# A change to a kernel

A Trainium2 kernel in raw Bass. Each change is traced through the code before it is run; then its result is given, and at the end why.

## The inputs

From the reference program:

~~~python
kernel_name = 'mk_audio_tower_d1_tok_audfeat768_r4_da238d'
~~~

The reference program's inputs, by name, type and shape:

~~~text
x: float32 [64, 256, 192]
L0_tok_W_w: float32 [192, 192]
L0_tok_W_b: float32 [192]
L0_tok_b: float32 [192]
L0_tok_V_w: float32 [1, 192]
L0_tok_V_b: float32 [1]
L0_tok_P_w: float32 [192, 192]
L0_tok_P_b: float32 [192]
L0_attn_basis_w: float32 [64, 192]
L0_attn_core: float32 [64, 64]
L0_attn_head_residual: float32 [12, 64, 64]
L0_attn_value_w: float32 [192, 192]
L0_attn_value_b: float32 [192]
L0_ffn_gate_weight: float32 [8, 192]
L0_ffn_gate_bias: float32 [8]
L0_ffn_w1: float32 [8, 128, 192]
L0_ffn_w2: float32 [8, 192, 128]
L0_ffn_w3: float32 [8, 128, 192]
L0_ffn_sw1: float32 [128, 192]
L0_ffn_sw2: float32 [192, 128]
L0_ffn_sw3: float32 [128, 192]
~~~

## The kernel

This version passes the check below. Parts that the changes do not touch are left out, as marked.

~~~python
import numpy as np
import concourse.bass as bass
from concourse import mybir
from contextlib import ExitStack
F32 = mybir.dt.float32
F16 = mybir.dt.float16
I32 = mybir.dt.int32
ALU = mybir.AluOpType
ACT = mybir.ActivationFunctionType
AX = mybir.AxisListType
B, S, D = 64, 256, 192
PL, STRIDE = 4, 2
P = (S - PL) // STRIDE + 1
NH, R = 12, 64
HD = D // NH
HV = HD + 1
U = 4
NU = NH // U
UW = U * P
NP = NH // 2
QW = NP * P
E, TOPK, G = 8, 2, 4
I = 128
NE = E + 1
CUT = D + 1 - 128
# ... lines 26 to 32 stand in the diff
HEADS_MADE, AMAX_SPREAD, ATTN_SPLIT, HEADS_SPLIT = 1, 2, 3, 4
LOADS = {3: "w2", 4: "w3", 6: "w1"}
CHUNKS = {7: ("w2", 0), 8: ("w2", 1), 9: ("w2", 2), 10: ("w3", 0), 11: ("w3", 1), 12: ("w3", 2),
          13: ("w1", 0), 14: ("w1", 1), 15: ("w1", 2)}
FFN_MAX, FFN_ROW, FFN_TOP, FFN_ALL, FFN_SCALES = 16, 17, 18, 19, 20
HI_SPLITS = {21 + m: ("w2", m) for m in range(5)}
HI_SPLITS.update({26 + m: ("w3", m) for m in range(12)})
HI_SPLITS.update({38 + m: ("w1", m) for m in range(12)})
LO_SPLITS = {23 + m: ("w2", m) for m in range(5)}
LO_SPLITS.update({28 + m + m // 4 * 4: ("w3", m) for m in range(8)})
LO_SPLITS.update({40 + m: ("w1", m) for m in range(8)})
OVERWRITES = {18: (5, 5), 27: (17, 13), 45: (29, 21)}
def on(n):
    return 0 <= n < B
# ... lines 47 to 49 left out
    for it in range(LAST):
# ... lines 51 to 53 left out
def audio_tower(nc, x, x_t, w_tok, b_tok, v_tok, vb_tok, p_tok, attn_w, attn_vb, core, head_res,
                gate_w, gate_b, w1, w3, w2, eye, out):
    with ExitStack() as ctx:
        def sb(name, shape, dt=F32):
            return ctx.enter_context(nc.sbuf_tensor(name, shape, dt))
# ... lines 59 to 69 left out
        eye16 = sb("eye16", [128, 128], F16)
# ... lines 71 to 82 left out
        stage = sb("stage", [128, 64 * 53])
# ... lines 84 to 104 left out
        eps = sb("eps", [128, 1])
        minus_half = sb("minus_half", [128, 1])
# ... lines 107 to 118 left out
        mv = sb("mv", [P, 2, 2, 2])
# ... lines 120 to 127 left out
        z2T_flat = sb("z2T", [128, B * 3 * P], F16)
        z2T = z2T_flat[:].rearrange("p (b c n) -> p b c n", b=B, c=3)
        lat_a = sb("lat_a", [128, RING, P], F16)
        lat_b = sb("lat_b", [128, RING, P], F16)
        lat_d = sb("lat_d", [128, 2, 2 * P], F16)
        q_pair = sb("q_pair", [128, 2, QW], F16)
        q_lows = sb("q_lows", [128, 2, QW], F16)
        vals = sb("vals", [P, 2, NH, HV])
        q_a = sb("q_a", [128, RING, NH * P], F16)
# ... lines 137 to 146 stand in the diff
        FW = 3 * NE * I
        end = B * 3 * P // 2
        w1_raw, w3_raw = (late[:, end - m * FW:end - (m - 1) * FW].rearrange("p (a n) -> p a n", a=3) for m in (1, 2))
        w2_raw = late[:, end - 2 * FW - NE * D:end - 2 * FW].rearrange("p (e d) -> p e d", e=NE)
        ffn = {"w1": (W1, w1_raw, w1_hi, w1_lo), "w3": (W3, w3_raw, w3_hi, w3_lo)}
# ... lines 152 to 169 left out
        q_bank, max_bank, s_bank, ctx_bank = (bank(n) for n in ("q_bank", "max_b", "s_bank", "ctx_b"))
        banks = [tok_bank, pool_bank, lat_bank, s_bank, q_bank, max_bank, ctx_bank, turn_bank]
        att_ps = turn_bank[0:P, 0:NU * 128].rearrange("p (h d) -> p h d", d=32)
        lat16 = lat_bank[:, :].bitcast(F16)
        turn16 = turn_bank[:, :].bitcast(F16)
        s = {n: sem(n) for n in (
            "tok_params", "attn_params", "head_params", "w1_params", "w3_params", "w2_params",
# ... lines 177 to 183 stand in the diff
            "tanh_done", "win_exp", "pooledT_copied", "h_copied", "xn1", "z1T_copied", "lat_hi", "q_hi",
            "exp_done", "maxT_copied", "ctxT_copied", "xn2", "z2_hi", "z2T_copied",
            "score_done", "win_max_done", "win_z_done", "win_r_done", "stats1", "mv1", "lat_lo", "val_done",
# ... lines 187 to 193 stand in the diff
        block = ctx.enter_context(nc.Block())
        @block.sync
        def _(sp):
            def load_tokens(n):
                if on(n):
                    if n >= 2:
                        sp.wait_ge(s["tok_psum"], n - 1)
                    sp.dma_start(xT[0:KT, n % 2, :, :],
                                 x_t[n, :, :].rearrange("(t p) q -> p t q", t=2)
                                 ).then_inc(s[f"xT_in{n % 2}"], 16)
            def load_frames(n):
                if on(n):
                    if n >= 2:
                        sp.wait_ge(s["half_done"], n - 1)
                    sp.dma_start(wins[:, n % 2, :, :].rearrange("p l d -> p (l d)"),
                                 windows(x)[n, :, :]).then_inc(s[f"wins_in{n % 2}"], 16)
            def shift_scores(n):
# ... lines 211 to 220 stand in the diff
                    for r in (0, R):
                        for c in (0, 1):
                            sp.dma_start(q_a[r:r + R, n % RING, c * QW:(c + 1) * QW],
                                         q_pair[c * R:(c + 1) * R, n % 2, :]).then_inc(s[f"spread{n % RING}"], 16)
            def spread_lo(n):
                if on(n):
                    sp.wait_ge(s["q_lo"], NU * (n + 1))
                    for c in (0, 1):
                        sp.dma_start(q_b[0:R, n % RING, c * QW:(c + 1) * QW],
                                     q_lows[c * R:(c + 1) * R, n % 2, :]).then_inc(s[f"spread{n % RING}"], 16)
            def spread_max(n):
                if on(n):
                    sp.wait_ge(s["maxT_copied"], n + 1)
                    sp.dma_start(q_b[R:R + 2, n % RING, :].rearrange("r (h n) -> r h n", h=NH),
                                 max_hlT[:, n % 2, :]).then_inc(s[f"max_rows{n % RING}"], 16)
            for dst, src in ((w_tok_s[:], w_tok), (b_tok_s[96:128, :], b_tok)):
                sp.dma_start(dst, src).then_inc(s["tok_params"], 16)
            load_tokens(0)
            for dst, src in ((v_tok_s[:], v_tok), (vb_s[:], vb_tok), (eye_s[:], eye)):
                sp.dma_start(dst, src).then_inc(s["tok_params"], 16)
            load_frames(0)
            sp.dma_start(head_raw, head_res).then_inc(s["head_params"], 16)
            sp.dma_start(core_raw, core).then_inc(s["head_params"], 16)
            load_tokens(1)
            for dst, src in ((attn_raw, attn_w), (gate_raw[:], gate_w)):
                sp.dma_start(dst, src).then_inc(s["attn_params"], 16)
            sp.dma_start(p_tok_s[:], p_tok).then_inc(s["attn_params"], 16)
            for dst, src in ((value_b[:], attn_vb), (gate_bias[:], gate_b)):
# ... lines 249 to 263 stand in the diff
                                 ).then_inc(s["ffn_rows"], 16)
                if it == FFN_ALL:
                    sp.wait_ge(s["ffn_top"], 1)
                    sp.dma_start(amax_all[:, W1:NSC], amax_top_ffn[:].unsqueeze(1).to_broadcast([1, 128, 3])
                                 ).then_inc(s["ffn_all"], 16)
            walk(step)
            def copy_last_block(k):
                if k < 2 * NG:
                    g = k % NG
                    if k < NG:
                        sp.wait_ge(s["z2T_copied"], TB * (g + 1))
                    if k >= 3:
                        sp.wait_ge(s["h3_psum"], k - 2 if k < NG + 3 else NG + E * (k - NG - 2))
# ... lines 277 to 288 left out
            for g in range(NG - 1):
                sp.wait_ge(s["acc_done"], E * (g + 1) + NG)
                store(TB * g, TB)
                copy_last_block(NG + 3 + g)
            for half_ in range(2):
                sp.wait_ge(s["last_acc"], half_ + 1)
                store(B - TB + 2 * half_, 2)
            sp.wait_ge(s["stored"], 2 * 16 * (NG + 1))
        @block.gpsimd
        def _(pool):
# ... lines 299 to 305 stand in the diff
            def weigh(n):
                if on(n):
# ... lines 308 to 312 left out
            def halve(n):
# ... lines 314 to 319 left out
            def pool_up(n):
# ... lines 321 to 328 left out
            def variance(n):
# ... lines 330 to 335 left out
            def power_of(n):
# ... lines 337 to 345 left out
            def first_shift(n):
                if on(n):
                    pool.wait_ge(s["rstd_done"], n + 1)
                    pool.tensor_scalar(shift[:, n % 2, 0:1], mv[:, n % 2, 0, 0:1], rstd[:, n % 2, 0:1], -1.0,
                                       ALU.mult, ALU.mult).then_inc(s["shift1"], 1)
            def second_shift(n):
                if LAG <= n < B + LAG:
                    pool.wait_ge(s["rstd_done"], n + 1)
                    pool.tensor_scalar(shift[:, n % 2, 1:2], mv[:, n % 2, 1, 0:1], rstd[:, n % 2, 1:2], -1.0,
                                       ALU.mult, ALU.mult).then_inc(s["shift2"], 1)
            def first_hi(n):
                if on(n):
                    pool.wait_ge(s["xn1"], n + 1)
                    if n >= 2:
                        pool.wait_ge(s["z1T_psum"], n - 1)
                    pool.tensor_copy(z1[:, n % 2, 0:D], xn1[:, n % 2, :]).then_inc(s["z1_hi"], 1)
            def first_lo(n):
                if on(n):
# ... lines 364 to 369 stand in the diff
                    pool.wait_ge(s["z2_hi"], n + 1)
                    pool.tensor_tensor(z2[:, n % 2, D:2 * D], xn2[:, n % 2, :], z2[:, n % 2, 0:D],
                                       ALU.subtract).then_inc(s["z2_done"], 1)
            def inner_los(n, half_):
                for m in range(2):
# ... lines 375 to 377 left out
                    part = slice(m * HALF, (m + 1) * HALF)
                    pool.tensor_tensor(inner_lo[:, half_, part], inner[:, half_, part], inner_hi[:, half_, part],
# ... lines 380 to 394 stand in the diff
                    if name == "w2":
                        part = slice(2 * m, min(2 * m + 2, NE))
                        pool.tensor_scalar(w2_hi[:, part, :], w2_raw[:, part, :], inverse[:, W2:W2 + 1], None,
                                           ALU.mult).then_inc(s["ffn_hi"], 1)
                    else:
                        (c, raw, hi, lo), tile = ffn[name], m // 4
                        cols = slice(m % 4 * FW // 12, (m % 4 + 1) * FW // 12)
                        pool.tensor_scalar(hi[:, tile, cols], raw[:, tile, cols], inverse[:, c:c + 1], None,
# ... lines 403 to 410 stand in the diff
                for e in range(n):
# ... lines 412 to 418 stand in the diff
            def tanh(n):
                if on(n):
                    act.wait_ge(s["tok_psum"], n + 1)
                    act.activation(tok_bank[:, 0:2 * D], tok_bank[:, 0:2 * D], ACT.Tanh).then_inc(s["tanh_done"], 1)
            def window_exp(n):
# ... lines 424 to 430 left out
            def copy_pooledT(n):
# ... lines 432 to 437 left out
            def copy_h(n):
                if on(n):
                    act.wait_ge(s["h_psum"], n + 1)
                    act.wait_ge(s["win_r_done"], n + 1)
                    act.activation(res[:, n, :], pool_bank[0:P, 0:D], ACT.Copy,
                                   scale=win_r[:, n % 2, :]).then_inc(s["h_copied"], 1)
            def first_norm(n):
# ... lines 445 to 450 left out
            def copy_z1T(n):
# ... lines 452 to 458 left out
            def latent_low_rows(n):
                if on(n):
                    act.wait_ge(s["lat_psum"], n + 1)
                    if n >= 2:
                        act.wait_ge(s["max_psum"], NU * (n - 1))
                    act.activation(lat_d[R:128, n % 2, P:2 * P], lat_bank[R:128, 0:P], ACT.Copy)
            def latent_high_rows(n):
                if on(n):
                    act.activation(lat_d[0:R, n % 2, 0:P], lat_bank[0:R, 0:P], ACT.Copy)
            def latent_again(n):
                if on(n):
                    if n >= RING:
                        act.wait_ge(s["s_psum"], NU * (n - RING + 1))
                    act.activation(lat_a[0:R, n % RING, :], lat_bank[0:R, 0:P], ACT.Copy).then_inc(s["lat_hi"], 1)
            def query_hi(u, n):
                if on(n):
                    act.wait_ge(s["q_psum"], NU * n + u + 1)
                    if n >= 2 and u == 0:
                        act.wait_ge(s[f"spread{(n - 2) % RING}"], 16 * 6 * ((n - 2) // RING + 1))
                    act.activation(q_pair[:, n % 2, u * 2 * P:(u + 1) * 2 * P], q_bank[:, 0:2 * P],
                                   ACT.Copy).then_inc(s["q_hi"], 1)
            def copy_maxT(n):
                if on(n):
                    act.wait_ge(s["maxT_psum"], n + 1)
                    if n >= 2:
                        act.wait_ge(s[f"max_rows{(n - 2) % RING}"], 16 * ((n - 2) // RING + 1))
                    act.activation(max_hlT[:, n % 2, :], lat16[0:2 * NH, 0:P], ACT.Copy).then_inc(s["maxT_copied"], 1)
            def exps(u, n):
                if on(n):
# ... lines 488 to 500 stand in the diff
            def second_norm(n):
                if on(n):
                    act.wait_ge(s["shift2"], n + 1)
                    if n >= 2:
                        act.wait_ge(s["z2_done"], n - 1)
# ... lines 506 to 514 left out
            def copy_z2T(n):
                if on(n):
# ... lines 517 to 520 left out
                    act.activation(z2T[:, n, :, :], turn16[:, 0:384].rearrange("p (c n) -> p c n", c=3)[:, :, 0:P],
                                   ACT.Copy).then_inc(s["z2T_copied"], 1)
# ... lines 523 to 528 left out
            def inner_his(n, half_):
                for m in range(2):
                    act.wait_ge(s["inner_done"], 2 * n + m + 1)
                    if n >= 2 and m == 0:
                        act.wait_ge(s["y_psum"], n - 1)
                    part = slice(m * HALF, (m + 1) * HALF)
# ... lines 535 to 560 stand in the diff
                elif part == "w3":
                    act.dma_start(w3_raw, w3.rearrange("p (a n) -> p a n", a=3)).then_inc(s["w3_params"], 16)
                elif part == "w1":
                    act.dma_start(w1_raw, w1.rearrange("p (a n) -> p a n", a=3)).then_inc(s["w1_params"], 16)
# ... lines 565 to 572 left out
            act.wait_ge(s["logits_copied"], B)
# ... lines 574 to 578 left out
        def _(dve):
# ... lines 580 to 663 left out
            def split_lo(name, m):
                before = {"w2": 0, "w3": 5, "w1": 17}[name]
                last = m + 4 if name == "w3" and m >= 4 else m
# ... lines 667 to 677 left out
            def score_token(c, n):
# ... lines 679 to 688 left out
            def window_max(n):
                if on(n):
                    dve.wait_ge(s[f"shifted{n % 2}"], 16 * (n // 2 + 1))
                    dve.tensor_reduce(win_top[:, n % 2, :], score[0:P, n % 2, :], AX.X, ALU.max,
                                      negate=True).then_inc(s["win_max_done"], 1)
            def window_sum(n):
# ... lines 695 to 700 left out
            def window_recip(n):
                if on(n):
                    dve.wait_ge(s["win_z_done"], n + 1)
                    if n >= 2:
                        dve.wait_ge(s["h_copied"], n - 1)
                    dve.reciprocal(win_r[:, n % 2, :], pooled[:, n % 2, D:D + 1]).then_inc(s["win_r_done"], 1)
            def first_stats(n):
                if on(n):
                    dve.wait_ge(s["h_copied"], n + 1)
                    if n >= 1:
                        dve.wait_ge(s["mv1"], n)
                    dve.bn_stats(stats[:, 0, :], res[:, n, :]).then_inc(s["stats1"], 1)
            def first_mean(n):
                if on(n):
                    dve.wait_ge(s["stats1"], n + 1)
                    if n >= 2:
                        dve.wait_ge(s["shift1"], n - 1)
                    dve.bn_aggr(mv[:, n % 2, 0, :], stats[:, 0, :]).then_inc(s["mv1"], 1)
            def latent_lo(n):
                if on(n):
                    dve.wait_ge(s["lat_hi"], n + 1)
                    dve.tensor_tensor(lat_a[R:128, n % RING, :], lat_bank[R:128, 0:P], lat_d[R:128, n % 2, P:2 * P],
                                      ALU.subtract).then_inc(s["lat_lo"], 1)
            def value_copy(n):
# ... lines 725 to 731 stand in the diff
                        ALU.mult, ALU.add).then_inc(s["val_done"], 1)
            def query_lo(u, n):
                if on(n):
                    dve.wait_ge(s["q_hi"], NU * n + u + 1)
                    cols = slice(u * 2 * P, (u + 1) * 2 * P)
                    dve.tensor_tensor(q_lows[:, n % 2, cols], q_bank[:, 0:2 * P], q_pair[:, n % 2, cols],
                                      ALU.subtract).then_inc(s["q_lo"], 1)
            def maxima(u, n):
                if on(n):
                    dve.wait_ge(s["max_psum"], NU * n + u + 1)
                    dve.tensor_reduce(row_max[:, n % 2, :].rearrange("p (a q) -> p q a", a=2)[:, 2 * u:2 * u + 2, :],
                                      max_bank[0:P, 0:UW].rearrange("p (q a m) -> p q a m", q=2, a=2),
                                      AX.X, ALU.max).then_inc(s["max_done"], 1)
            def max_hi(n):
# ... lines 746 to 751 left out
            def max_lo(n):
                if on(n):
                    dve.wait_ge(s["max_hi"], n + 1)
                    dve.scalar_tensor_tensor(max_hl[:, n % 2, NH:2 * NH], row_max[:, n % 2, :], -1.0 / SHIFT,
                                             max_hl[:, n % 2, 0:NH], ALU.mult, ALU.subtract
                                             ).then_inc(s["max_hl_done"], 1)
# ... lines 758 to 761 left out
            def attention_scale(n):
                if on(n):
                    dve.wait_ge(s["recip_done"], n + 1)
                    dve.tensor_tensor(att_ps[:, :, 0:HD], att_ps[:, :, 0:HD],
                                      recip[:].unsqueeze(2).to_broadcast([P, NH, HD]),
                                      ALU.mult).then_inc(s["att_done"], 1)
            def residual(n):
                if on(n):
                    dve.wait_ge(s["att_done"], n + 1)
                    row = res[:, n, :].rearrange("p (h d) -> p h d", d=HD)
                    dve.tensor_tensor(row, att_ps[:, :, 0:HD], row, ALU.add).then_inc(s["res_done"], 1)
            def second_stats(n):
                if on(n):
                    dve.wait_ge(s["res_done"], n + 1)
                    if n >= 1:
                        dve.wait_ge(s["mv2"], n)
                    dve.bn_stats(stats[:, 1, :], res[:, n, :]).then_inc(s["stats2"], 1)
            def second_mean(n):
                if on(n):
                    dve.wait_ge(s["stats2"], n + 1)
                    if n + LAG >= LAG + 2:
                        dve.wait_ge(s["shift2"], n - 1)
                    dve.bn_aggr(mv[:, (n + LAG) % 2, 1, :], stats[:, 1, :]).then_inc(s["mv2"], 1)
            def gate_logits(n):
                if on(n):
                    dve.wait_ge(s["logit_psum"], n + 1)
                    dve.tensor_reduce(logits[:, n, :], turn_bank[0:P, 0:2 * E].rearrange("p (c e) -> p e c", c=2),
                                      AX.X, ALU.add).then_inc(s["logits_copied"], 1)
# ... lines 790 to 796 left out
            def accumulate(n, g, e, half_):
# ... lines 798 to 800 left out
                for b in range(TB):
                    y = banks[4 + 2 * half_ + b // 2][0:P, (b % 2) * 256:(b % 2) * 256 + D]
                    r = res[:, TB * g + b, :]
                    weight = down_scale[0:P, :] if e == E else choice[:, TB * g + b, e:e + 1]
                    ins = dve.scalar_tensor_tensor(r, y, weight, r, ALU.mult, ALU.add)
                    if n == NE * NG - 1 and b % 2:
                        ins.then_inc(s["last_acc"], 1)
# ... lines 808 to 836 stand in the diff
                    measure_attn()
                    spread_amax()
# ... lines 839 to 842 left out
                if it in CHUNKS:
                    measure(*CHUNKS[it])
                if it == FFN_MAX:
                    join_amax()
                if it == FFN_TOP:
                    top_amax()
                if it == FFN_SCALES:
                    scale_ffn()
                if it in LO_SPLITS:
                    split_lo(*LO_SPLITS[it])
                if it == B + 11:
# ... lines 854 to 861 stand in the diff
                steps[0] += 1
                ins.then_inc(s["gate_step"], 1)
# ... lines 864 to 868 left out
            def of_group(values):
                return (values.rearrange("p b g -> p (b g)").unsqueeze(2).to_broadcast([P, B * G, E // G]))
            def gate_part(m):
# ... lines 872 to 893 left out
                elif m < 5 + E:
                    compare(rank, masked, comp, E, m - 5)
                elif m == 5 + E:
                    then(dve.scalar_tensor_tensor(masked, rank, TOPK - 0.5, sig, ALU.is_lt, ALU.mult))
                    then(dve.tensor_reduce(norm[:, :, 0], masked, AX.X, ALU.add))
                elif m == 6 + E:
                    then(dve.tensor_scalar(norm, norm, 1e-6, None, ALU.add))
                    then(dve.reciprocal(norm, norm))
# ... lines 902 to 907 stand in the diff
                accumulate(n, n, E, n % 2)
                gate_part(n)
            def experts(g, last=False):
                for e in range(E):
                    n = NG + E * g + e
                    if not (last and e == E - 1):
                        inners(n + 1, 1 - e % 2)
                    accumulate(n, g, e, e % 2)
# ... lines 916 to 918 left out
        def _(pe):
            def mm(out_, lhsT, rhs, start=True, stop=True):
                return pe.matmul(out_, lhsT, rhs, start=start, stop=stop)
            def split_product(out_, left, right):
                terms = [(0, 0), (1, 0), (2, 0), (0, 1), (1, 1)]
                for m, (tile, lo) in enumerate(terms):
                    last = mm(out_, left(tile, lo), right(tile, lo), start=(m == 0), stop=(m == len(terms) - 1))
                return last
            def norm_transposes(dst16, z, par):
                for c in range(3):
                    last = pe.transpose(dst16[:, c * 128:c * 128 + P], z[:, par, c * 128:(c + 1) * 128],
                                        eye16[0:P, 0:P])
                return last
            def token_layer(c, n):
                if on(n):
# ... lines 934 to 940 left out
                    for tile, k in enumerate((KT, KT + 1)):
                        last = mm(tok_bank[:, c * D:(c + 1) * D], xT[0:k, n % 2, tile, c * 128:(c + 1) * 128],
                                  w_tok_s[0:k, tile, :], start=(tile == 0), stop=(tile == 1))
                    if c == 1:
                        last.then_inc(s["tok_psum"], 1)
            def bank_free(*readers):
                for done, n in readers:
                    if on(n):
# ... lines 949 to 955 stand in the diff
                mm(s_bank[:, 128:132], ones_row[:], amax_diag[:]).then_inc(s["amax_psum"], 1)
            def pooled_transposes(n, *readers):
                if on(n):
# ... lines 959 to 961 left out
                    for tile, at in enumerate((0, CUT)):
                        last = pe.transpose(pool_bank[:, tile * P:(tile + 1) * P], pooled[:, n % 2, at:at + 128],
                                            eye_s[0:P, 0:P])
                    last.then_inc(s["pooledT_psum"], 1)
            def pooled_layer(n, *readers):
                if on(n):
# ... lines 968 to 971 left out
                    for tile in range(2):
                        last = mm(pool_bank[0:P, 0:D], pooledT[:, n % 2, tile * P:(tile + 1) * P], p_tok_s[:, tile, :],
                                  start=(tile == 0), stop=(tile == 1))
                    last.then_inc(s["h_psum"], 1)
            def first_transposes(n, *readers):
                if on(n):
                    bank_free(*readers)
                    pe.wait_ge(s["z1_done"], n + 1)
                    norm_transposes(lat16, z1, n % 2).then_inc(s["z1T_psum"], 1)
            def latent_layer(n, *readers):
                if on(n):
# ... lines 983 to 985 left out
                    pe.wait_ge(s["z1T_copied"], n + 1)
                    split_product(lat_bank[:, 0:P], lambda tile, lo: (attn_lo if lo else attn_hi)[:, tile, 0:128],
                                  lambda tile, lo: z1T[:, n % 2, tile, :]).then_inc(s["lat_psum"], 1)
            def max_transpose(n, *readers):
# ... lines 990 to 996 stand in the diff
                        pe.wait_ge(s["heads_ready"], 1)
                    if u == 0:
                        pe.wait_ge(s["lat_lo"], n + 1)
                    if n >= 1 or u:
                        pe.wait_ge(s["q_lo"], NU * n + u)
                    for k in range(2):
                        o = q_bank[:, k * P:(k + 1) * P]
                        mm(o, head_hi[:, 2 * u + k, :], lat_a[:, n % RING, :], stop=False)
                        last = mm(o, head_lo[:, 2 * u + k, :], lat_a[:, n % RING, :], start=False)
                    last.then_inc(s["q_psum"], 1)
            def max_scores(u, n, vals_before=-1):
                if on(n):
# ... lines 1009 to 1012 left out
                    for k in range(2):
                        c = (2 * u + k) * P
                        last = mm(max_bank[0:P, k * 2 * P:(k + 1) * 2 * P], q_pair[:, n % 2, c:c + P],
                                  lat_d[:, n % 2, :])
                    last.then_inc(s["max_psum"], 1)
            def value_layer(n, u, before):
                if on(n):
                    if n == 0:
                        pe.wait_ge(s["attn_ready"], 1)
                    if before >= 0:
                        pe.wait_ge(s["max_done"], NU * B if before >= B else NU * before + u + 1)
                    pe.wait_ge(s["z1T_copied"], n + 1)
                    split_product(max_bank[0:P, 0:D], lambda tile, lo: z1T[:, n % 2, tile, :],
                                  lambda tile, lo: (attn_lo if lo else attn_hi)[:, tile, 128:AW]
                                  ).then_inc(s["val_psum"], 1)
            def scores(u, n):
                if on(n):
# ... lines 1030 to 1036 stand in the diff
                    cols = slice(u * UW, (u + 1) * UW)
# ... lines 1038 to 1054 stand in the diff
                    bank_free(*readers)
                    pe.wait_ge(s["ctxT_copied"], n + 1)
                    for u in range(NU):
                        last = pe.transpose(turn_bank[0:P, u * 128:(u + 1) * 128], ctxT[:, n % 2, u * P:(u + 1) * P],
                                            eye_s[:])
                    last.then_inc(s["att_psum"], 1)
            def second_transposes(n, *readers):
                if on(n):
                    bank_free(*readers)
                    pe.wait_ge(s["z2_done"], n + 1)
                    norm_transposes(turn16, z2, n % 2).then_inc(s["z2T_psum"], 1)
            def gate_layer(n, *readers):
                if on(n):
                    bank_free(*readers)
                    pe.wait_ge(s["z2T_copied"], n + 1)
                    for tile in range(3):
                        last = mm(turn_bank[0:P, 0:2 * E], z2T[:, n, tile, :],
# ... lines 1072 to 1079 left out
            def full_row(n, first, opens):
# ... lines 1081 to 1091 left out
                last = mm(h, lo[:, 0, cols], z[:, :, 0, :], start=False, stop=not opens)
                if not opens:
                    last.then_inc(s[done], 1)
            def full_rows(n, opens):
                full_row(n, 0, opens)
                full_row(n, 2, opens)
# ... lines 1098 to 1112 left out
            def down(n, e, half_):
                if n >= 2:
                    pe.wait_ge(s["acc_done"], n - 1)
                for b in range(TB):
# ... lines 1117 to 1119 left out
                    cols = slice(b * P, (b + 1) * P)
                    mm(y, inner_hi[:, half_, cols], w2_hi[:, e, :], stop=False)
                    mm(y, inner_hi[:, half_, cols], w2_lo[:, e, :], start=False, stop=False)
# ... lines 1123 to 1151 stand in the diff
                    wait_all(("score_done", B), ("maxT_copied", B), ("lat_lo", B), ("z2T_copied", TB),
                             ("ffn_hi", 29), ("ffn_lo", 21))
                    full_row(0, 0, True)
                if it == B + 9:
                    full_row(0, 2, True)
                if it == B + 10:
                    wait_all(("h_copied", B), ("exp_done", NU * B), ("z2T_copied", 3 * TB))
                    half_rows(0, False)
                    half_rows(1, True)
                if it == B + 11:
                    full_row(1, 0, False)
                if it == B + 12:
                    full_row(1, 2, False)
# ... lines 1165 to 1178 stand in the diff
                full_rows(n + 1, False)
                down(n, tile_of(n)[1], 0)
            down(NE * NG - 1, E - 1, 1)
def kernel(**inputs):
# ... lines 1183 to 1204 left out
    w1 = np.concatenate([v["L0_ffn_w1"].reshape(E * I, D), v["L0_ffn_sw1"]])
    w3 = np.concatenate([v["L0_ffn_w3"].reshape(E * I, D), v["L0_ffn_sw3"]])
    w2 = np.concatenate([v["L0_ffn_w2"], v["L0_ffn_sw2"][None]])
# ... lines 1208 to 1221 left out
        "w1": three_tiles(w1).reshape(128, 3 * NE * I),
        "w3": three_tiles(w3).reshape(128, 3 * NE * I),
# ... lines 1224 to 1236 left out
~~~

## The check

Each version is built for the chip and then run in the instruction-level simulator with its race detector on. The run must end, and the outputs must be finite and agree with the reference within bounds. A version can fail by a data race, a semaphore race, a deadlock, NaN or inf, wrong values, a read of memory that it has not written, or a refusal by the build. The simulator fills memory that was never written with NaN and refuses most reads of bytes that still belong to an earlier tile.

## Change 1, to the kernel above

~~~diff
--- before.py
+++ after.py
@@ -26,7 +26,7 @@
 SHIFT = 2.0 ** 15
 TB = 4
 NG = B // TB
-LAST = B + 15
+LAST = B + 14
 KT = D // 2
 LAG = 4
 RING = 3
@@ -137,10 +137,10 @@
         attn_raw = q_a[:].rearrange("p a n -> p (a n)").bitcast(F32)[:, 0:3 * AW].rearrange("p (a n) -> p a n", a=3)
         q_b = sb("q_b", [128, RING, NH * P], F16)
         row_max = sb("row_max", [P, 2, NH])
-        max_hl = sb("max_hl", [P, 2, 2 * NH], F16)
+        max_hl = sb("max_hl", [P, 2, 128], F16)
         max_hlT = sb("max_hlT", [2 * NH, 2, P], F16)
-        probs = stage[0:P, 0:2 * UW].rearrange("p (a n) -> p a n", a=2)
-        ctxT = stage[:, 2 * UW:2 * UW + 2 * NU * P].rearrange("p (a n) -> p a n", a=2)
+        probs = stage[0:P, 0:4 * UW].rearrange("p (a n) -> p a n", a=4)
+        ctxT = stage[:, 4 * UW:4 * UW + 2 * NU * P].rearrange("p (a n) -> p a n", a=2)
         recip = sb("recip", [P, NH])
         logits = sb("logits", [P, B, E])
         late = z2T_flat[:].bitcast(F32)
@@ -177,7 +177,7 @@
             "amax_part", "amaxT_psum", "amax_diag", "amax_psum", "ffn_amax", "ffn_rows", "ffn_top", "ffn_all", "prep", "consts", "tok_ready", "attn_ready", "heads_ready", "ffn_scaled",
             "ffn_hi", "ffn_lo", "zd_in0", "zd_in1", "zd_in2",
             "xT_in0", "xT_in1", "wins_in0", "wins_in1", "shifted0", "shifted1",
-            "max_rows0", "max_rows1", "max_rows2", "lat_b0", "lat_b1", "lat_b2", "spread0", "spread1", "spread2",
+            "max_rows0", "max_rows1", "max_rows2", "spread0", "spread1", "spread2",
             "tok_psum", "pooledT_psum", "h_psum", "z1T_psum", "lat_psum",
             "val_psum", "q_psum", "max_psum", "s_psum", "ctx_psum", "maxT_psum", "att_psum",
             "z2T_psum", "logit_psum",
@@ -187,7 +187,7 @@
             "q_lo", "max_done", "max_hi", "max_hl_done", "recip_done", "att_done", "res_done", "stats2", "mv2",
             "logits_copied",
             "prod_done", "half_done", "pooled_done", "vpe_done", "rstd_done", "shift1", "shift2",
-            "z1_hi", "z1_done", "z2_done",
+            "z1_hi", "z1_done", "z2_done", "lat_copied",
             "gate_tanh", "gate_step", "ranks_started", "h1_psum", "h3_psum", "silu_done", "inner_done",
             "inner_hi_done", "inner_lo_done", "y_psum", "acc_done", "last_acc", "stored",
         )}
@@ -211,10 +211,6 @@
                 if on(n):
                     sp.wait_ge(s["score_done"], n + 1)
                     sp.dma_start(score[0:P, n % 2, 2:4], score[1:128, n % 2, 0:2]).then_inc(s[f"shifted{n % 2}"], 16)
-            def spread_latent(n):
-                if on(n):
-                    sp.wait_ge(s["lat_hi"], n + 1)
-                    sp.dma_start(lat_b[0:R, n % RING, :], lat_a[0:R, n % RING, :]).then_inc(s[f"lat_b{n % RING}"], 16)
             def spread_hi(n):
                 if on(n):
                     sp.wait_ge(s["q_hi"], NU * (n + 1))
@@ -249,15 +245,14 @@
                 sp.dma_start(dst, src).then_inc(s["attn_params"], 16)
             load_frames(1)
             def step(it):
-                if it >= 2:
-                    load_tokens(it)
-                spread_hi(it - 8)
-                spread_lo(it - 8)
-                if it >= 3:
-                    load_frames(it - 1)
-                spread_max(it - 8)
-                spread_latent(it - 7)
-                shift_scores(it - 1)
+                spread_lo(it - 12)
+                spread_max(it - 12)
+                if it >= 8:
+                    load_frames(it - 6)
+                if it >= 4:
+                    load_tokens(it - 2)
+                shift_scores(it - 5)
+                spread_hi(it - 11)
                 if it == FFN_ROW:
                     sp.wait_ge(s["ffn_amax"], 10)
                     sp.dma_start(amax_row[:].rearrange("o (p c) -> o p c", c=3), amax[:, W1:NSC]
@@ -299,7 +294,7 @@
             for m, (place, value) in enumerate((
                     (xT[KT:KT + 1, :, 1, :], 1.0), (pooled[:, :, D:D + 1], 1.0), (vals[:, :, :, HD:HV], 1.0),
                     (q_b[R:128, :, :], 0.0), (lat_b[R:128, :, :], 0.0), (lat_b[R:R + 2, :, :], SHIFT),
-                    (eps[:], 1e-5), (minus_half[:], -0.5), (lat_d[:], 0.0), (mv[:], 1.0),
+                    (eps[:], 1e-5), (minus_half[:], -0.5), (lat_d[:], 0.0), (max_hl[:], 0.0), (mv[:], 1.0),
                     (ones_row[:], 1.0))):
                 pool.memset(place, value).then_inc(s["consts"], 1)
                 pool.wait_ge(s["consts"], m + 1)
@@ -364,6 +359,10 @@
                     pool.wait_ge(s["z1_hi"], n + 1)
                     pool.tensor_tensor(z1[:, n % 2, D:2 * D], xn1[:, n % 2, :], z1[:, n % 2, 0:D],
                                        ALU.subtract).then_inc(s["z1_done"], 1)
+            def latent_copy(n):
+                if on(n):
+                    pool.wait_ge(s["lat_hi"], n + 1)
+                    pool.tensor_copy(lat_b[0:R, n % RING, :], lat_a[0:R, n % RING, :]).then_inc(s["lat_copied"], 1)
             def second_lo(n):
                 if on(n):
                     pool.wait_ge(s["xn2"], n + 1)
@@ -380,15 +379,16 @@
                                        ALU.subtract).then_inc(s["inner_lo_done"], 1)
             def step(it):
                 second_lo(it - 13)
-                second_shift(it - 7)
-                halve(it - 3)
-                variance(it - 6)
-                power_of(it - 6)
-                first_shift(it - 6)
-                pool_up(it - 3)
-                first_hi(it - 6)
-                first_lo(it - 6)
-                weigh(it - 2)
+                variance(it - 8)
+                power_of(it - 8)
+                first_shift(it - 8)
+                first_hi(it - 8)
+                first_lo(it - 8)
+                latent_copy(it - 9)
+                weigh(it - 5)
+                second_shift(it - 8)
+                halve(it - 5)
+                pool_up(it - 5)
                 if it in HI_SPLITS:
                     name, m = HI_SPLITS[it]
                     pool.wait_ge(s["ffn_scaled"], 1)
@@ -403,8 +403,6 @@
                                            ALU.mult).then_inc(s["ffn_hi"], 1)
                 if it == B + 12:
                     inner_los(0, 0)
-                if it == B + 14:
-                    inner_los(1, 1)
             walk(step)
             started = 0
             for ranks, n in ((group_rank, G), (rank, E)):
@@ -412,7 +410,7 @@
                     pool.memset(ranks[:, :, e:e + 1], float(n - 1 - e)).then_inc(s["ranks_started"], 1)
                     started += 1
                     pool.wait_ge(s["ranks_started"], started)
-            for n in range(2, NE * NG):
+            for n in range(1, NE * NG):
                 inner_los(n, n % 2)
         @block.scalar
         def _(act):
@@ -488,13 +486,13 @@
                     if u == 0 and n == 0:
                         act.wait_ge(s["heads_ready"], 1)
                     act.wait_ge(s["s_psum"], NU * n + u + 1)
-                    if n >= 1 or u >= 2:
-                        act.wait_ge(s["ctx_psum"], NU * n + u - 1)
-                    act.activation(probs[:, (n + u) % 2, :], s_bank[0:P, 0:UW], ACT.Exp,
+                    if n >= 2 or n == 1 and u:
+                        act.wait_ge(s["ctx_psum"], n if u else n - 1)
+                    act.activation(probs[:, (NU * n + u) % 4, :], s_bank[0:P, 0:UW], ACT.Exp,
                                    scale=exp_scale[0:P, :]).then_inc(s["exp_done"], 1)
             def copy_ctxT(n):
                 if on(n):
-                    act.wait_ge(s["ctx_psum"], NU * (n + 1))
+                    act.wait_ge(s["ctx_psum"], n + 1)
                     if n >= 2:
                         act.wait_ge(s["att_psum"], n - 1)
                     act.activation(ctxT[:, n % 2, :], ctx_bank[:, 0:NU * P], ACT.Copy).then_inc(s["ctxT_copied"], 1)
@@ -535,26 +533,26 @@
                     act.activation(inner_hi[:, half_, part], inner[:, half_, part],
                                    ACT.Copy).then_inc(s["inner_hi_done"], 1)
             def step(it):
-                query_hi(2, it - 8)
+                copy_ctxT(it - 11)
+                query_hi(2, it - 9)
+                copy_z1T(it - 8)
+                exps(0, it - 10)
                 second_hi(it - 12)
+                latent_low_rows(it - 8)
+                latent_high_rows(it - 8)
+                latent_again(it - 8)
                 second_norm(it - 12)
-                latent_low_rows(it - 7)
-                exps(0, it - 9)
-                latent_high_rows(it - 7)
-                latent_again(it - 7)
+                exps(1, it - 10)
+                copy_h(it - 6)
+                query_hi(0, it - 8)
+                copy_maxT(it - 9)
+                exps(2, it - 10)
+                first_norm(it - 7)
+                window_exp(it - 3)
+                query_hi(1, it - 8)
                 tanh(it - 1)
-                copy_h(it - 5)
-                exps(1, it - 9)
-                query_hi(0, it - 7)
-                copy_maxT(it - 8)
-                first_norm(it - 6)
-                window_exp(it - 2)
-                exps(2, it - 9)
-                query_hi(1, it - 7)
+                copy_pooledT(it - 5)
                 copy_z2T(it - 13)
-                copy_ctxT(it - 9)
-                copy_pooledT(it - 4)
-                copy_z1T(it - 6)
                 part = LOADS.get(it)
                 if part == "w2":
                     act.dma_start(w2_raw, w2).then_inc(s["w2_params"], 16)
@@ -725,7 +723,7 @@
                 if on(n):
                     dve.wait_ge(s["val_psum"], n + 1)
                     if n >= 2:
-                        dve.wait_ge(s["ctx_psum"], NU * (n - 1))
+                        dve.wait_ge(s["ctx_psum"], n - 1)
                     dve.scalar_tensor_tensor(
                         vals[:, n % 2, :, 0:HD], max_bank[0:P, 0:D].rearrange("p (h d) -> p h d", d=HD),
                         power[0:P, VALUE:VALUE + 1], value_b[0:P, :].rearrange("p (h d) -> p h d", d=HD),
@@ -808,29 +806,29 @@
                 if n < NE * NG - 1:
                     ins.then_inc(s["acc_done"], 1)
             def step(it):
+                attention_scale(it - 11)
+                max_hi(it - 9)
+                residual(it - 11)
+                latent_lo(it - 8)
+                second_stats(it - 11)
+                max_lo(it - 9)
+                second_mean(it - 11)
+                value_copy(it - 9)
+                first_stats(it - 6)
+                window_recip(it - 4)
+                query_lo(0, it - 8)
+                window_max(it - 3)
+                gate_logits(it - 14)
+                first_mean(it - 6)
+                maxima(0, it - 8)
+                window_sum(it - 3)
+                query_lo(1, it - 8)
+                score_token(0, it - 1)
+                maxima(1, it - 8)
+                score_token(1, it - 1)
+                query_lo(2, it - 8)
                 attention_recip(it - 10)
-                attention_scale(it - 10)
-                first_mean(it - 6)
-                residual(it - 10)
-                window_max(it - 2)
-                second_stats(it - 10)
-                query_lo(2, it - 8)
-                second_mean(it - 10)
                 maxima(2, it - 8)
-                latent_lo(it - 7)
-                max_hi(it - 8)
-                max_lo(it - 8)
-                score_token(0, it - 1)
-                value_copy(it - 8)
-                gate_logits(it - 15)
-                query_lo(0, it - 7)
-                window_recip(it - 4)
-                score_token(1, it - 1)
-                maxima(0, it - 7)
-                query_lo(1, it - 7)
-                window_sum(it - 3)
-                first_stats(it - 5)
-                maxima(1, it - 7)
                 if it == HEADS_MADE:
                     make_heads()
                 if it == AMAX_SPREAD:
@@ -854,8 +852,6 @@
                     inners(0, 0)
                 if it == B + 13:
                     inners(1, 1)
-                if it == B + 14:
-                    accumulate(0, 0, E, 0)
             walk(step)
             steps = [0]
             def then(ins):
@@ -902,6 +898,7 @@
                     then(dve.tensor_scalar(norm, norm, down_scale[0:P, :], None, ALU.mult))
                 else:
                     then(dve.tensor_tensor(choice[:], masked, norm.to_broadcast([P, B, E]), ALU.mult))
+            accumulate(0, 0, E, 0)
             gate_part(0)
             for n in range(1, NG):
                 inners(n + 1, (n + 1) % 2)
@@ -949,7 +946,7 @@
                         pe.wait_ge(done, n + 1)
                         return
             def spread_amax():
-                pe.wait_ge(s["consts"], 11)
+                pe.wait_ge(s["consts"], 12)
                 pe.wait_ge(s["amax_part"], 1)
                 pe.transpose(s_bank[0:4, 0:128], amax[:, 0:4], eye_s[:]).then_inc(s["amaxT_psum"], 1)
                 pe.wait_ge(s["amax_diag"], 1)
@@ -990,7 +987,7 @@
                 if on(n):
                     bank_free(*readers)
                     pe.wait_ge(s["max_hl_done"], n + 1)
-                    pe.transpose(lat16[0:2 * NH, 0:P], max_hl[:, n % 2, :], eye16[0:P, 0:P]).then_inc(s["maxT_psum"], 1)
+                    pe.transpose(lat16[:, 0:P], max_hl[:, n % 2, :], eye16[0:P, 0:P]).then_inc(s["maxT_psum"], 1)
             def queries(u, n):
                 if on(n):
                     if u == 0 and n == 0:
@@ -1030,7 +1027,7 @@
                     if u == 0:
                         turn = n // RING + 1
                         pe.wait_ge(s[f"max_rows{n % RING}"], 16 * turn)
-                        pe.wait_ge(s[f"lat_b{n % RING}"], 16 * turn)
+                        pe.wait_ge(s["lat_copied"], n + 1)
                         pe.wait_ge(s[f"spread{n % RING}"], 16 * 6 * turn)
                     if n >= 1 or u:
                         pe.wait_ge(s["exp_done"], NU * n + u)
@@ -1038,17 +1035,17 @@
                     mm(s_bank[0:P, 0:UW], lat_a[:, n % RING, :], q_a[:, n % RING, cols], stop=False)
                     mm(s_bank[0:P, 0:UW], lat_b[:, n % RING, :], q_b[:, n % RING, cols],
                        start=False).then_inc(s["s_psum"], 1)
-            def weighted(u, n):
-                if on(n):
-                    pe.wait_ge(s["exp_done"], NU * n + u + 1)
-                    if u == 0:
-                        pe.wait_ge(s["val_done"], n + 1)
-                        if n >= 1:
-                            pe.wait_ge(s["ctxT_copied"], n)
-                    for h in range(U):
-                        last = pe.matmul(ctx_bank[32 * h:32 * h + HV, u * P:(u + 1) * P],
-                                         vals[:, n % 2, u * U + h, :], probs[:, (n + u) % 2, h * P:(h + 1) * P],
-                                         start=True, stop=True, tile_position=(0, 32 * h))
+            def weighted(n):
+                if on(n):
+                    pe.wait_ge(s["exp_done"], NU * (n + 1))
+                    pe.wait_ge(s["val_done"], n + 1)
+                    if n >= 1:
+                        pe.wait_ge(s["ctxT_copied"], n)
+                    for u in range(NU):
+                        for h in range(U):
+                            last = pe.matmul(ctx_bank[32 * h:32 * h + HV, u * P:(u + 1) * P], vals[:, n % 2, u * U + h, :],
+                                             probs[:, (NU * n + u) % 4, h * P:(h + 1) * P],
+                                             start=True, stop=True, tile_position=(0, 32 * h))
                     last.then_inc(s["ctx_psum"], 1)
             def attention_transposes(n, *readers):
                 if on(n):
@@ -1123,29 +1120,27 @@
                     last = mm(y, inner_lo[:, half_, cols], w2_hi[:, e, :], start=False)
                 last.then_inc(s["y_psum"], 1)
             def step(it):
+                max_transpose(it - 9, (s["lat_lo"], it - 8), (s["z1T_copied"], it - 8), (s["maxT_copied"], it - 10))
+                scores(2, it - 10)
+                gate_layer(it - 14, (s["res_done"], it - 11), (s["z2T_copied"], it - 14), (s["logits_copied"], it - 15))
+                token_layer(1, it - 1)
+                max_scores(0, it - 8, vals_before=it - 9)
+                queries(1, it - 8)
+                second_transposes(it - 13, (s["logits_copied"], it - 14), (s["res_done"], it - 11), (s["z2T_copied"], it - 14))
+                pooled_transposes(it - 5, (s["h_copied"], it - 6), (s["pooledT_copied"], it - 6))
+                weighted(it - 10)
+                max_scores(1, it - 8)
+                queries(2, it - 8)
+                first_transposes(it - 7, (s["maxT_copied"], it - 9), (s["lat_lo"], it - 8), (s["z1T_copied"], it - 8))
+                scores(0, it - 9)
+                attention_transposes(it - 10, (s["z2T_copied"], it - 13), (s["logits_copied"], it - 14), (s["res_done"], it - 11))
+                max_scores(2, it - 8)
                 latent_layer(it - 7, (s["z1T_copied"], it - 7), (s["maxT_copied"], it - 9), (s["lat_lo"], it - 8))
-                token_layer(1, it - 1)
-                max_scores(2, it - 8)
+                token_layer(0, it)
+                scores(1, it - 9)
                 pooled_layer(it - 5, (s["pooledT_copied"], it - 5), (s["h_copied"], it - 6))
-                scores(1, it - 9)
-                gate_layer(it - 15, (s["res_done"], it - 10), (s["z2T_copied"], it - 14), (s["logits_copied"], it - 16))
                 value_layer(it - 8, 2, it - 8)
                 queries(0, it - 7)
-                max_transpose(it - 8, (s["lat_lo"], it - 7), (s["z1T_copied"], it - 7), (s["maxT_copied"], it - 9))
-                weighted(0, it - 9)
-                scores(2, it - 9)
-                max_scores(0, it - 7, vals_before=it - 8)
-                second_transposes(it - 13, (s["logits_copied"], it - 15), (s["res_done"], it - 10), (s["z2T_copied"], it - 14))
-                queries(1, it - 7)
-                weighted(1, it - 9)
-                pooled_transposes(it - 4, (s["h_copied"], it - 5), (s["pooledT_copied"], it - 5))
-                weighted(2, it - 9)
-                token_layer(0, it)
-                max_scores(1, it - 7)
-                first_transposes(it - 6, (s["maxT_copied"], it - 8), (s["lat_lo"], it - 7), (s["z1T_copied"], it - 7))
-                queries(2, it - 7)
-                attention_transposes(it - 9, (s["z2T_copied"], it - 13), (s["logits_copied"], it - 15), (s["res_done"], it - 10))
-                scores(0, it - 8)
                 if it == AMAX_SPREAD:
                     spread_amax()
                 if it == B + 8:
@@ -1165,14 +1160,10 @@
                 if it == B + 13:
                     wait_all(("q_lo", NU * B), ("max_done", NU * B), ("val_done", B), ("ctxT_copied", B))
                     down(0, E, 0)
-                if it == B + 14:
-                    full_row(2, 0, True)
             walk(step)
             wait_all(("logits_copied", B), ("res_done", B), ("z2T_copied", B))
-            full_row(2, 2, True)
             for n in range(2, NE * NG, 2):
-                if n > 2:
-                    full_rows(n, True)
+                full_rows(n, True)
                 half_rows(n, False)
                 half_rows(n + 1, True)
                 down(n - 1, tile_of(n - 1)[1], 1)
~~~

### Trace

1. Hunks in order.
 - `LAST` goes from B+15 to B+14, so `it` runs 0..77.
 - `max_hl` grows to 128 columns. `probs` has 4 slots, and `ctxT` moves up in `stage`.
 - Semaphores `lat_b0..2` go and `lat_copied` comes.
 - SP: `spread_latent` is removed and the step is reordered with new lags.
 - Pool: a memset of `max_hl`, a new `latent_copy`, a reordered step, and `inner_los(1,1)` moved after the walk.
 - ACT: `exps` uses slot `(NU*n+u)%4` with new `ctx_psum` waits, and the step is reordered.
 - DVE: the `value_copy` wait changes, the step is reordered, and `accumulate(0,0,E,0)` moves after the walk.
 - PE: `consts` wait 12, a full-width `max_transpose`, `lat_copied` in `scores`, one `weighted(n)` per token, the step reordered, and `full_row(2,...)` moved after the walk.

2. Sizes. P = 127 and UW = 508. `probs` ends at 4*508 = 2032 and `ctxT` at 2032 + 2*3*127 = 2794, while `stage` has 64*53 = 3392 columns. Both fit. `max_hl` grows by 2*104*2 = 416 bytes per partition, which is small.

3. Does a `probs` slot get overwritten early? Let k = 3n+u; the slot was last used by k-4. For u=0 that is token n-2, u=2, needing `ctx_psum` n-1. For u=1 or 2 it is token n-1, needing `ctx_psum` n. The wait is `n if u else n-1`. At n=1, u=0, k=3 is a fresh slot. Closed. `ctx_psum` now counts tokens, and `copy_ctxT` (n+1) and `value_copy` (n-1) agree.

4. Are the new `max_hl` columns written before the transpose reads them? Pool memsets all of `max_hl` as the tenth of 12 `consts` entries. PE waits `consts` 12 in `spread_amax` at it=2, and `max_transpose(0)` comes at it=9. DVE's writes of columns 0..23 follow `max_psum`, hence PE. The output `lat16[:, 0:P]` is f16 and covers four quadrants. Its readers are awaited through `lat_lo`, which itself follows `lat_hi`. Closed.

5. `latent_copy`: is `lat_b[0:R, n%3]` still being read by `scores(2,n-3)`? `latent_copy` waits `lat_hi` n+1. `latent_again` raises that only after `s_psum >= NU*(n-RING+1)`, which is token n-3's third score. `scores` waits `lat_copied` n+1. GpSimd reads and writes SBUF only here. Closed.

6. PE against ACT, middle trip T=30. `scores(1,21)` needs `exps(0,21)`, at ACT it=31. Before it ACT meets `copy_ctxT(20)` (from `weighted(20)`, earlier in PE step 30), `query_hi(2,22)` (`queries(2,22)`, earlier) and `copy_z1T(23)` (`first_transposes(23)`, earlier). `attention_transposes(20)` needs `copy_ctxT(20)`, first in ACT step 31, after `copy_z2T(17)` at the end of step 30, whose `second_transposes(17)` is also earlier. No cycle among the printed waits.

7. PE against Pool, same trip. `first_transposes(23)` needs `z1_done` for token 23, from Pool it=31. `first_shift(23)` there follows `variance(23)`, whose second half is token 19, from `second_mean(19)` at DVE it=30. That instruction needs `attention_transposes(19)` from PE it=29. No cycle.

8. SP now runs with shifted lags: `load_tokens(it - 2)`, `shift_scores(it - 5)`, `load_frames(it - 6)`. An SP step `it` therefore serves the other engines' step it-2: `shift_scores(n)` is at SP it=n+5, while DVE's `window_max(it - 3)` wants it at DVE it=n+3. Without other waits SP may simply run ahead, as its data waits refer to older work. `load_tokens(30)` at SP it=32 needs only `tok_psum` 29, from token 28.

9. Which SP waits are still keyed to absolute `it`? `FFN_MAX, FFN_ROW, FFN_TOP, FFN_ALL` remain 16, 17, 18, 19, and the blocks testing them still stand at the end of the SP and DVE steps. SP at it=19 runs `sp.wait_ge(s["ffn_top"], 1)`. DVE calls `top_amax()` under `if it == FFN_TOP`, at the end of its step 18. Can DVE reach the end of step 18 while SP stands in step 19?

10. DVE step 18 contains `window_max(15)`, before `top_amax()`. It waits `shifted1 >= 16*(15//2+1) = 128`, that is eight odd-numbered shifts: 1, 3, 5, 7, 9, 11, 13, 15. `shift_scores(15)` is issued by SP at it=20. Through it=19 SP has issued tokens 0..14, of which seven are odd, so `shifted1` stops at 112. DVE waits for SP it=20, SP waits in it=19 for `ffn_top`, and `ffn_top` waits for the end of DVE step 18. This is a cycle. In the old step, `shift_scores(it - 1)` against `window_max(it - 2)` put token 16's shift in SP step 17, well before the FFN wait, so the old lags left no such cycle.

11. Is the same cycle met one stage earlier? SP it=17 waits `ffn_amax >= 10` after `shift_scores(12)`. `CHUNKS` gives nine `measure` calls on DVE its 7..15, and `join_amax()` comes at DVE it=16. The bodies are left out. If nine measures plus the join make the ten, SP waits for the end of DVE step 16. That step holds `window_max(13)`, which needs `shifted1 >= 112`, while SP through it=17 has issued odd tokens 1..11, giving 96. The stop would then already be at it=17. If the measures alone gave ten, DVE step 15 needs only `shift_scores(12)`, already issued, and the run would stop at it=19 instead.

12. Could another instruction raise `ffn_top`? The increment's body is left out, but SP reads `amax_top_ffn` right after the wait, and the only printed producer call is `top_amax()` on DVE at `FFN_TOP`. No other engine's printed step has an `FFN_TOP` branch. The semaphore is waited at 1, and `top_amax()` is called only at `FFN_TOP`, so nothing from an earlier trip meets it.

13. Tail, briefly. `gate_layer(63)` falls at it=77, the last trip. `full_rows(2)` replaces its two halves, `inner_los(1,1)` joins the later loop, and `accumulate(0)` precedes `gate_part(0)`. Whether ACT's left-out tail uses it=B+14 is not shown. The run does not get that far.

14. Weighing. Buffers, PSUM readers and the new waits close. The SP lag makes SP fall two steps behind while its FFN waits keep their absolute step numbers. SP, at it=17 or at the latest it=19, and DVE, at it=16 or 18, should wait for each other on every schedule. The forecast is a deadlock.

Verdict before the run: it deadlocks (chance of passing: 4 in 100).

### Result

The version deadlocked.

~~~text
DeadlockException: Deadlock detected!
simulate(): machine quiescent with 9 timeline(s) still parked — deadlock:
  Core 0: SP waits for DVE, DVE waits for PE, PE waits for SP.
  Core 0: SP is stuck at I-208 (DMACopy, kernel.py:258): ffn_amax (Sem110) is 8 and must be >= 10. DVE I-9210 (TensorReduce, kernel.py:645) would add 1, but comes 2 instructions after I-9206, where DVE is stuck; 1 more instruction would add to it.
  Core 0: DVE is stuck at I-9206 (Reciprocal, kernel.py:759): att_psum (Sem148) is 5 and must be >= 6. PE I-14609 (Matmult, kernel.py:1055) would add 1, but comes 7 instructions after I-14601, where PE is stuck; 58 more instructions would add to it.
  Core 0: PE is stuck at I-14601 (EventSemaphore, just before kernel.py:918): max_rows0 (Sem131) is 32 and must be >= 48. SP I-213 (DMACopy, kernel.py:230) would add 16, but comes 3 instructions after I-208, where SP is stuck; 19 more instructions would add to it.
  Core 0: PL is stuck at I-1507 (EventSemaphore, just before kernel.py:370): xn2 (Sem162) is 4 and must be >= 5. ACT I-4465 (Activation, kernel.py:504) would add 1, but comes 9 instructions after I-4452, where ACT is stuck; 59 more instructions would add to it.
  Core 0: ACT is stuck at I-4452 (EventSemaphore, just before kernel.py:491): s_psum (Sem145) is 18 and must be >= 19. PE I-14604 (Matmult, kernel.py:918) would add 1, but co
~~~

## Trying a fix

Step 11 found it: SP's `ffn_amax` wait stands in trip 17. DVE's `attention_recip(5)` wants `att_psum` 6, PE's `scores(0, 6)` wants `max_rows0` 48, but `spread_max(6)` is in SP trip 18. Both SP waits must follow `spread_max(7)` and `spread_max(9)`: trips 19 and 21.

~~~diff
--- before.py
+++ after.py
@@ -254,9 +254,9 @@
                 shift_scores(it - 5)
                 spread_hi(it - 11)
-                if it == FFN_ROW:
+                if it == FFN_ROW + 2:
                     sp.wait_ge(s["ffn_amax"], 10)
                     sp.dma_start(amax_row[:].rearrange("o (p c) -> o p c", c=3), amax[:, W1:NSC]
                                  ).then_inc(s["ffn_rows"], 16)
-                if it == FFN_ALL:
+                if it == FFN_ALL + 2:
                     sp.wait_ge(s["ffn_top"], 1)
                     sp.dma_start(amax_all[:, W1:NSC], amax_top_ffn[:].unsqueeze(1).to_broadcast([1, 128, 3])
~~~

Before SP's trip 19 wait, `spread_max(7)` lets DVE finish trip 16; before its trip 21 wait, `spread_max(9)` lets DVE finish trip 18. The `ffn_rows` copy needs DVE only through trip 16, and `ffn_all` arrives before the end of DVE trip 20 can pass. Counts and space stay unchanged. The unshown ACT tail under the shorter `LAST` and races in the reordered steps are the remaining risks, so passing is likely but not sure. Chance of passing: 77 in 100.

The patched version passed the check.

The messages show that the `ffn_amax` wait stood too early; that the `ffn_top` wait did too follows from the code, since DVE's step 18 needs `spread_max(9)` from SP step 21. The passing run was in the simulator, not on a chip. "Step 11 found it" holds for the wait in trip 17 only: the chain through `attention_recip(5)` and `scores(0, 6)` came from the messages. The patch cures the cycle and keeps the reordered steps; the two FFN copies go out two SP trips later. Neither edit was tested alone. "Both SP waits must follow" holds only while `CHUNKS`, `FFN_MAX` and `FFN_TOP` stay put: moving the measures, the join and `top_amax()` early enough on DVE could also serve. The forecast rests on left-out code for ACT's tail and for what `top_amax()` and `scale_ffn()` wait for.

## Why change 1 failed

An engine's queue does not pass an unmet wait, so an FFN wait of SP holds back the DMAs of all its later steps. With `spread_max(it - 12)` against `scores(0, it - 9)`, PE step d needs SP step d+3. Before the change both stood at `it - 8`, so SP step 17 had already issued token 9 ahead of its wait, and DVE step 16 wanted nothing later. A chip would hang too: the Trainium skill's page on debugging hangs names unsatisfiable semaphore waits as a usual cause.

The trace in hindsight. Step 9 decided it, by setting the fixed FFN steps against SP's new lag; the forecast is right, but the cycle named is not the one met.
Step 8, "serves the other engines' step it-2": `spread_max` runs three steps late (n+12 against `scores` at n+9).
Step 11, "DVE step 15 needs only `shift_scores(12)`": it also needs `attention_transposes(5)`, hence `spread_max(6)` from SP step 18. DVE stops there, before the `window_max(13)` of step 16; the alternative stop at it=19 fails for the same reason.
Step 14, "at it=16 or 18" for DVE: it is 15, and PE is in the cycle.
The result bears out step 11's guess over left-out bodies: nine measures and a join make ten. Step 7 rests on the left-out `variance`. The `ffn_top` cycle of step 10 is gone in the patched version, where that wait follows `shift_scores(15)`.

To carry over. When a queue's pipeline lags are changed, recheck every one-off wait tied to an absolute step: its producer, and whatever stands ahead of the producer in its own queue, must need nothing that the waiting queue issues after that wait, following the chain through all engines and data paths.
